# A change to a kernel

A Trainium2 kernel in raw Bass. Each change is traced through the code before it is run; then its result is given, and at the end why.

## The inputs

From the reference program:

~~~python
kernel_name = 'mk_vit_tower_d4_tok_img768_r4_6240df'
~~~

The reference program's inputs, by name, type and shape:

~~~text
x: float32 [16, 96, 96, 3]
L0_tok_W: float32 [768, 192]
L0_tok_class_emb: float32 [1, 1, 192]
L0_tok_pos_emb: float32 [1, 37, 192]
L0_attn_w_qkv: float32 [576, 192]
L0_attn_w_proj: float32 [192, 192]
L0_attn_b_proj: float32 [192]
L0_ffn_W_qkv: float32 [576, 192]
L0_ffn_b_qkv: float32 [576]
L0_ffn_W_gate: float32 [8, 192]
L0_ffn_b_gate: float32 [8]
L0_ffn_A: float32 [8, 16, 192]
L0_ffn_B_lora: float32 [8, 576, 16]
L0_ffn_W_proj: float32 [192, 192]
L0_ffn_b_proj: float32 [192]
L1_attn_Wq: float32 [192, 192]
L1_attn_Wk: float32 [192, 192]
L1_attn_bk: float32 [192]
L1_attn_Wv: float32 [192, 192]
L1_attn_bv: float32 [192]
L1_attn_gq: float32 [192]
L1_attn_gk: float32 [192]
L1_attn_Wo: float32 [192, 192]
L1_attn_bo: float32 [192]
L1_ffn_gumbel_weights: float32 [3]
L1_ffn_n1l_g: float32 [192]
L1_ffn_n1l_b: float32 [192]
L1_ffn_n1s_g: float32 [192]
L1_ffn_n1s_b: float32 [192]
L1_ffn_w_qkv: float32 [192, 576]
L1_ffn_w_proj: float32 [192, 192]
L1_ffn_b_proj: float32 [192]
L1_ffn_n2l_g: float32 [192]
L1_ffn_n2l_b: float32 [192]
L1_ffn_n2s_g: float32 [192]
L1_ffn_n2s_b: float32 [192]
L1_ffn_w_fc1: float32 [192, 768]
L1_ffn_b_fc1: float32 [768]
L1_ffn_w_fc2: float32 [768, 192]
L1_ffn_b_fc2: float32 [192]
L2_attn_w_qkv: float32 [192, 576]
L2_attn_w_proj: float32 [192, 192]
L2_attn_b_proj: float32 [192]
L2_ffn_weight_t: int8 [192, 192]
L2_ffn_bias: float32 [192]
L3_attn_w_qkv: float32 [192, 576]
L3_attn_b_qkv: float32 [576]
L3_attn_ln_gamma: float32 [192]
L3_attn_ln_beta: float32 [192]
L3_ffn_W1: float32 [8, 192, 768]
L3_ffn_b1: float32 [8, 768]
L3_ffn_W2: float32 [8, 768, 192]
L3_ffn_b2: float32 [8, 192]
L3_ffn_Wr: float32 [192, 8]
L3_ffn_br: float32 [8]
~~~

## The kernel

This version passes the check below. Parts that the changes do not touch are left out, as marked.

~~~python
import concourse.bass as bass
from concourse import mybir
from contextlib import ExitStack
B, TOK, D, H = 16, 37, 192, 12
HD = D // H
PAIRS = B // 2
GAP = 64
ROWS = GAP + TOK
T = B * TOK
HALF = D // 2
HH = H // 2
NG, HG = 4, 3
GR = HG * TOK
Q8 = 8
QT = Q8 * TOK
PATCH_K = 6
HID, MT = 768, 6
NE, RANK, TOPK = 8, 16, 2
CT = 5
TPAD = CT * 128
EPS = 1e-5
LORA_SCALE = 2.0
ACT_SCALE, EFF_SCALE = 0.02, 0.02 * 0.01
ROUND = 1.5 * 2.0 ** 23
SCALE = HD ** -0.5
SEGS = [("A_qkv", 3 * D), ("A_proj", D), ("B_qkv", 3 * D), ("B_gate", NE), ("B_down", 128), ("B_proj", D),
        ("C_qkv", 3 * D), ("C_proj", D), ("D_qkv", 3 * D), ("D_proj", D), ("D_fc1", HID),
        ("E_qkv", 3 * D), ("E_proj", D), ("G_qkv", 3 * D), ("H_gate", NE)]
SEG_DRAM, WCOLS = {}, 0
for _n, _w in SEGS:
    SEG_DRAM[_n] = WCOLS
    WCOLS += 2 * _w
LATE = SEG_DRAM["E_qkv"]
SEG_AT = {_n: (SEG_DRAM[_n] % LATE, _w) for _n, _w in SEGS}
W1_AT = WCOLS - LATE
W2_AT = W1_AT + 2 * 2 * HID
WT_COLS = W2_AT + 2 * MT * D
LOADS = [("A_qkv", "A_proj"), ("B_qkv", "B_proj"), ("C_qkv", "C_proj"), ("D_qkv", "D_fc1"), ("E_qkv", "H_gate")]
CONSTS = [("ident", 128), ("mask_k", HH), ("ones_g", 2 * HALF), ("mask_v", D), ("mask_kv", HH * (HD + 1)),
          ("tri", NE * NE), ("expand", 128), ("m96", 2 * D), ("m64", 2 * D), ("c96", 2), ("c64", 2)]
CONST_AT, CCOLS = {}, 0
for _n, _w in CONSTS:
    CONST_AT[_n] = (CCOLS, _w)
    CCOLS += _w
PARAMS = [("n1l_g", 2), ("n1l_b", 2), ("n1s_g", 2), ("n1s_b", 2), ("n2l_g", 2), ("n2l_b", 2), ("n2s_g", 2),
          ("n2s_b", 2), ("gq", 2), ("gk", 2), ("b_fc1", MT), ("b_fc2", 2), ("b1", NE * MT), ("gumbel", 3),
          ("bias_q", D), ("gamma", D), ("beta", D), ("pos", D), ("cls", D)]
PARAM_AT, PCOLS = {}, 0
for _n, _w in PARAMS:
    PARAM_AT[_n] = (PCOLS, _w)
    PCOLS += _w
LINEAR, SOFTMAX, COLUMN, POLY = "linear", "softmax", "column", "poly"
ATT = [("A", LINEAR), ("B", SOFTMAX), ("C", COLUMN), ("D", SOFTMAX), ("E", POLY), ("G", SOFTMAX)]
KIND = dict(ATT)
HAS_PROJ = "ABCDE"
DIRECT = [(0, 3), (3, 3), (6, 2)]
P8 = PAIRS // 2
VW = H * (HD + 1)
ZEROED = 8
LOADED_BY = {"A": "A_qkv", "B": "B_qkv", "C": "C_qkv", "D": "D_qkv", "E": "E_qkv"}
MLP_BR = [(0,), (0, 1, 2)]
KEEP = [D, D // 2, D // 3]
PHASES = ([("tok", "P")]
          + [("A", p) for p in ("T", "F", "M", "L", "Z", "P")]
          + [("B", p) for p in ("T", "G", "H", "F", "S", "X", "O", "P")]
          + [("C", p) for p in ("T", "K", "R", "S", "O", "P")]
          + [("D", p) for p in ("T", "F", "S", "X", "O", "P")] + [("D2", p) for p in ("T", "U", "V", "P")]
          + [("E", p) for p in ("T", "F", "S", "O", "P")]
          + [("F", p) for p in ("T", "P")]
          + [("G", p) for p in ("T", "F", "S", "X", "O", "Y")] + [("G2", "P")]
          + [("H", "T")])
LAG = 3
SCHEDULE = [(n, ph, q) for i in range(len(PHASES) + LAG) for q in range(2) if 0 <= i - LAG * q < len(PHASES)
            for n, ph in [PHASES[i - LAG * q]]]
NEXT_LN = {("tok", "P"): "A", ("A", "P"): "B", ("B", "P"): "C", ("C", "P"): "D", ("D", "P"): "D2", ("D2", "P"): "E",
           ("E", "P"): "F", ("F", "P"): "G", ("G", "Y"): "G2", ("G2", "P"): "H"}
def phase_jobs(n, ph, q):
    cs, ps = range(2 * q, 2 * q + 2), range(P8 * q, P8 * q + P8)
    kind = KIND.get(n)
    if n == "tok":
        return [("tok", c) for c in cs]
    if ph == "T":
        return [("nT", n, q, s) for s in range(2)]
    if (n, ph) == ("A", "F"):
        return [("q", n, q, s) for s in range(2)] + [("kv", p) for p in ps]
    if (n, ph) == ("A", "M"):
        return [("kvm", c, par) for c in cs for par in range(2)]
    if (n, ph) == ("A", "L"):
        return [("lo", c) for c in cs]
    if (n, ph) == ("A", "Z"):
        return [("oT", n, q, s) for s in range(2)]
    if ph == "G":
        return [("gate", q), ("a", q)]
    if ph == "H":
        return [("dT", q), ("dx", q)]
    if ph in ("F", "R"):
        return [(k, n, q, s) for s in range(2) for k in ("k", "q")]
    if ph == "K":
        return [("qk", p) for p in ps]
    if ph == "S":
        first = [("s", n, p) for p in ps] if kind == SOFTMAX else [("e", n, q, j) for j in range(3)]
        return first + [("v", n, p) for p in ps]
    if ph == "X":
        return [("t", n, p) for p in ps]
    if ph == "O":
        return [(k, n, q, s) for s in range(2) for k in (("d", "o") if kind == POLY else ("o",))]
    if ph == "U":
        return [("f1", q, 0, m) for m in range(MT)]
    if ph == "V":
        return [("f1", q, br, m) for br in MLP_BR[q][1:] for m in range(MT)] + [("f2", q, s) for s in range(2)]
    if (n, ph) == ("F", "P"):
        return [("int", c) for c in cs]
    if (n, ph) == ("G2", "P"):
        return []
    if (n, ph) == ("D2", "P") or ph == "Y":
        return [("back", n, c) for c in cs]
    assert ph == "P", (n, ph)
    return [("p", n, c) for c in cs]
def job_order():
    jobs = [j for step in SCHEDULE for j in phase_jobs(*step)]
    return jobs + [("gate", "H"), ("eT", 0), ("eT", 1)] + [("eb", c) for c in range(3)]
class Signal:
    def __init__(self, sem, events):
        self.sem, self.index, self.seen = sem, {e: i for i, e in enumerate(events)}, 0
    def inc(self, event):
        assert self.index[event] == self.seen, (event, self.seen)
        self.seen += 1
        return self.sem, 1
    def at(self, event):
        return self.sem, self.index[event] + 1
def build_tower(nc, patches, wpack, c128, consts, params, w8, b2e, w1, w2, out):
    F, FB = mybir.dt.float32, mybir.dt.bfloat16
    ALU, ACT, AX = mybir.AluOpType, mybir.ActivationFunctionType, mybir.AxisListType
    ctx = ExitStack()
    with ctx:
        def sb(name, shape, dt=F):
            return ctx.enter_context(nc.sbuf_tensor(name, shape, dt))
        def sem(name):
            return ctx.enter_context(nc.semaphore(name))
        wt = sb("weights", [128, WT_COLS])
        cst = sb("constants", [128, CCOLS])
        par = sb("parameters", [128, PCOLS])
        tokw = sb("tok_w", [128, PATCH_K, D])
        bup = sb("lora_up", [128, 3 * D])
        fc2w = sb("fc2_w", [128, MT, D])
        h = sb("h", [128, PAIRS, D])
        xn = sb("xn", [128, PAIRS, D])
        xy = sb("x2_y", [128, 2, 2, P8, D])
        x2 = [xy[:, q, 0] for q in range(2)]
        yt = [xy[:, q, 1] for q in range(2)]
        adrep = [xy[:, q].rearrange("p a c d -> p (a c d)")[:, 0:Q8 * GR].rearrange("p (i c) -> p i c", c=GR) for q in range(2)]
        nT = [sb(f"nT{s}", [97, B, GAP]) for s in range(2)]
        oT = [sb(f"oT{s}", [97, B, GAP]) for s in range(2)]
        qT = [sb(f"qT{s}", [96, T]) for s in range(2)]
        rep_raw = sb("rep", [128, 2, 2 * Q8 * GR])
        nrep = [[rep_raw[0:97, q, s * Q8 * GR:(s + 1) * Q8 * GR].rearrange("p (i c) -> p i c", c=GR) for s in range(2)] for q in range(2)]
        big = sb("arena_k", [128, 2, HH * T])
        bigf = big[:].rearrange("p q x -> p (q x)")
        kblk = [[big[0:96, q, s * HH * QT:(s + 1) * HH * QT].rearrange("p (i h k) -> p i h k", h=HH, k=TOK) for s in range(2)] for q in range(2)]
        patch = [big[:, q, 0:P8 * PATCH_K * ROWS].rearrange("p (c k t) -> p c k t", k=PATCH_K, t=ROWS) for q in range(2)]
        hid = [[big[:, q, b * MT * QT:(b + 1) * MT * QT].rearrange("p (m t) -> p m t", t=QT) for b in range(2)]
               + [rep_raw[:, q, :].rearrange("p (m t) -> p m t", t=QT)] for q in range(2)]
        hbuf = [bigf[:, b * MT * T:(b + 1) * MT * T].rearrange("p (m t) -> p m t", t=T) for b in range(2)]
        vblk_raw = sb("vblk", [128, B * NG * HALF])
        vblk = vblk_raw[0:GR].rearrange("p (i g c) -> p i g c", g=NG, c=HALF)
        ar = sb("arena_e", [128, PAIRS, H * TOK])
        et_raw = sb("et", [128, 2, NG, QT])
        et = [et_raw[0:GR, q] for q in range(2)]
        ad, dX, dispT = ([et_raw[0:r, q, x] for q in range(2)] for r, x in ((128, 0), (128, 1), (NE, 2)))
        eT = et_raw[0:NE].rearrange("p q g t -> p (q g t)")
        disp = sb("disp", [128, PAIRS, NE])
        gsm = sb("gates", [128, 4, PAIRS * NE])
# ... lines 173 to 197 left out
        PS = [ctx.enter_context(nc.psum_tensor(f"bank{b}", [128, 512], F)) for b in range(8)]
        def w(name, k, a=0, n=None):
            at, width = SEG_AT[name]
            n = width if n is None else n
            return wt[0:96 + k, at + k * width + a:at + k * width + a + n]
        def con(name, rows=128):
            at, width = CONST_AT[name]
            return cst[0:rows, at:at + width]
        def prm(name, rows=128):
            at, width = PARAM_AT[name]
            return par[0:rows, at:at + width]
# ... lines 209 to 213 left out
        def bank(j):
            return PS[where[j][0]]
        def filled(j):
            b, k = where[j]
            return bank_filled[b], k + 1
        def evacuated(j):
            b, k = where[j]
            return bank_read[b], k + 1
        def updated(name, c):
            job = {"tok": ("tok", c), "F": ("int", c), "D2": ("back", "D2", c), "G": ("back", "G", c)}.get(name, ("p", name, c))
            return g_done.at(c) if name == "G2" else evacuated(job)
        def freed(j):
            return bank_read[where[j][0]], 1
        loaded = {n: sem(f"loaded_{n}") for n in ["consts", "params", "tokw", "bup", "fc2w", "w8", "b2e"]
                  + [f"patch{c}" for c in range(2)] + [a for a, _ in LOADS]}
        lns = [e for n, ph, q in SCHEDULE for e in ([(NEXT_LN[n, ph], q)] if (n, ph) in NEXT_LN
                                                      else [("Cqk", q)] if ph == "K" else [])]
        norms = [(n, q) for n, ph, q in SCHEDULE if ph == "T" or n == "G2"]
        def steps(*which):
            return [(n, q) for n, ph, q in SCHEDULE if (n, ph) in which]
        g_done = Signal(sem("g_done"), [c for _, q in steps(("G2", "P")) for c in (2 * q, 2 * q + 1)])
        var_ready = Signal(sem("var_ready"), lns)
        rstd_ready = Signal(sem("rstd_ready"), lns)
        xn_ready = Signal(sem("xn_ready"), norms)
        rep_ready = [Signal(sem(f"rep_ready{s}"), steps(*[(n, "T") for n in "BCDEG"])) for s in range(2)]
        adrep_ready = Signal(sem("adrep_ready"), steps(("B", "H")))
        h_plus = Signal(sem("h_plus"), steps(("C", "T"), ("D", "P"), ("F", "T")))
        smax = [(n, p) for n, q in steps(*[(n, "S") for n in "BDG"]) for p in range(P8 * q, P8 * q + P8)]
# ... lines 242 to 244 left out
        direct = [(n, q, j) for n, q in steps(("C", "S"), ("E", "S")) for j in range(3)]
# ... lines 246 to 252 left out
        gates = [q for _, q in steps(("B", "G"))] + ["H"]
# ... lines 254 to 272 left out
        scratch = nc.dram_tensor("h_compact", (T, D), F).ap()
        crow = [min(128, T - 128 * c) for c in range(CT)]
        block = ctx.enter_context(nc.Block())
        def spaced(j):
            return bank(j)[0:96, :].rearrange("p (i k) -> p i k", k=GAP)[:, :, 0:TOK]
        @block.sync
        def _(sp):
# ... lines 280 to 284 left out
            sp.dma_start(b2t[:], b2e).then_inc(loaded["b2e"], 16)
            for first, last in LOADS:
                a, z = SEG_AT[first][0], SEG_AT[last][0] + 2 * SEG_AT[last][1]
                late = first == "E_qkv"
                if late:
                    for c in (1, 3):
                        sp.wait_ge(*updated("B", c))
                d = SEG_DRAM[first]
                sp.dma_start(wt[0:97, a:z], wpack[:, d:d + z - a]).then_inc(loaded[first], 16)
                if first == "A_qkv":
                    sp.dma_start(bup[:], c128[:, PATCH_K * D:PATCH_K * D + 3 * D]).then_inc(loaded["bup"], 16)
                if first == "C_qkv":
                    sp.dma_start(fc2w[:], c128[:, PATCH_K * D + 3 * D:].rearrange("p (m d) -> p m d", d=D)).then_inc(loaded["fc2w"], 16)
            for c in (1, 3):
                sp.wait_ge(*updated("D2", c))
            for b in range(2):
                sp.dma_start(w1b[:, b], w1[b]).then_inc(w1_loaded[b], 16)
                sp.dma_start(w2b[:, b], w2[b]).then_inc(w2_loaded[b], 16)
            for c in (1, 3):
                sp.wait_ge(*updated("G2", c))
            hd = scratch.rearrange("(p i k) d -> i k p d", i=2, k=TOK)
            for i in range(2):
# ... lines 307 to 321 left out
        def _(pool):
            g = nc.gpsimd
            links = [0]
            def link(ins):
                links[0] += 1
                ins.then_inc(pool_chain, 1)
                pool.wait_ge(pool_chain, links[0])
# ... lines 329 to 344 left out
            def root_qk(q):
                pool.wait_ge(*var_ready.at(("Cqk", q)))
                a = slice(2 * P8 * q, 2 * P8 * q + 2 * P8)
                link(g.tensor_scalar(rtmp[0:ROWS, a], mv_qk[0:ROWS, a, 1], EPS, None, ALU.add))
                g.tensor_tensor(rstd_qk[0:ROWS, a], rtmp[0:ROWS, a], mhalf[0:ROWS, a], ALU.pow).then_inc(*rstd_ready.inc(("Cqk", q)))
                pool.wait_ge(*rstd_ready.at(("Cqk", q)))
            def add_to_h(n, q, src):
                a = slice(P8 * q, P8 * q + P8)
                g.tensor_tensor(h[0:ROWS, a], h[0:ROWS, a], src, ALU.add).then_inc(*h_plus.inc((n, q)))
                pool.wait_ge(*h_plus.at((n, q)))
# ... lines 355 to 368 left out
            def mix_fc2(i):
                for c in range(4):
                    pool.wait_ge(*filled(("tok", c)))
                g.tensor_scalar(fc2s[i], fc2w[:, :, 0:KEEP[i]], prm("gumbel")[:, i:i + 1], None, ALU.mult).then_inc(mixed, 1)
                pool.wait_ge(mixed, i + 1)
            for n, ph, q in SCHEDULE:
                if (n, ph, q) == ("A", "F", 0):
                    mix_small()
# ... lines 377 to 404 left out
        def _(act):
# ... lines 406 to 408 left out
            def mark(ins):
                links[0] += 1
                ins.then_inc(act_chain, 1)
            def normalise(n, q):
                act.wait_ge(*rstd_ready.at((n, q)))
                for p in range(P8):
                    r = P8 * q + p
                    src, dst = (yt[q][0:ROWS, p], x2[q][0:ROWS, p]) if n in ("D2", "G2") else (h[0:ROWS, r], xn[0:ROWS, r])
                    ins = sc.activation(dst, src, ACT.Identity, scale=rstd[0:ROWS, r:r + 1], bias=nmr[0:ROWS, r:r + 1])
                    if n == "D" or p < P8 - 1:
# ... lines 419 to 427 left out
            def nt_copy(n, q):
# ... lines 429 to 431 left out
                dst = nT[0][0:96, Q8 * q:Q8 * q + Q8, 0:TOK]
                if n in ("D", "D2"):
                    ln = ("n1" if n == "D" else "n2") + ("l" if q == 0 else "s")
                    sc.activation(dst, src, ACT.Identity, bias=prm(ln + "_b", 96)[:, 0:1], scale=prm(ln + "_g", 96)[:, 0:1]).then_inc(*freed(j))
# ... lines 436 to 443 left out
            def key_blocks(n, q):
                j = ("k", n, q, 0)
                act.wait_ge(*filled(j))
                mask = maskg[:, 0] if n == "C" else con("mask_k", 96)
                src = spaced(j) if n == "C" else bank(j)[0:96, 0:QT].rearrange("p (i k) -> p i k", k=TOK)
                for x in range(HH):
                    ins = sc.activation(kblk[q][0][:, :, x], src, ACT.Copy, scale=mask[:, x:x + 1])
                    if x < HH - 1:
                        mark(ins)
                ins.then_inc(*freed(j))
            act.wait_ge(zeroed, ZEROED)
            act.wait_ge(loaded["params"], 16)
            act.wait_ge(loaded["consts"], 16)
            for n, ph, q in SCHEDULE:
                ps = range(P8 * q, P8 * q + P8)
                kind = KIND.get(n)
                if ph == "T" or n == "G2":
                    normalise(n, q)
                if ph == "T" and n != "F":
# ... lines 463 to 531 left out
            def gelus(e, i, b):
                at = PARAM_AT["b1"][0]
                src = par[:, bass.ds(at + (i * 2 + b) * MT, MT)] if e is None else par[:, at + e * MT:at + e * MT + MT]
                sc.activation(b1cur[:, b], src, ACT.Copy).then_inc(b1_ready, 1)
                act.wait_ge(b1_ready, i * 2 + (b + 1))
                if e is None:
                    act.wait_ge(fc2_done, i * 6 + (3 * (b + 1) - 6))
                for m in range(MT):
                    for c in range(2):
                        act.wait_ge(fc1_done, i * 24 + (12 * b + 2 * m + c + 1))
                        sc.activation(hbuf[b][:, m, QT * c:QT * c + QT], PS[(2 * m + c) % 4][:, 0:QT], ACT.Gelu,
                                      bias=b1cur[:, b, m:m + 1]).then_inc(gelu_done, 1)
# ... lines 544 to 549 left out
        def _(dve):
            v = nc.vector
            links = [0]
            def mark(ins):
                links[0] += 1
                ins.then_inc(dve_chain, 1)
            def settle():
                dve.wait_ge(dve_chain, links[0])
            def link(ins):
                mark(ins)
                settle()
            def moments(n, q, upd):
                for p in range(P8 * q, P8 * q + P8):
                    if p % 2 == 0:
                        dve.wait_ge(*updated(upd, p // 2))
                    mark(v.bn_stats(stats[0:ROWS, p], yt[q][0:ROWS, p % P8] if n in ("D2", "G2") else h[0:ROWS, p]))
                settle()
                for p in range(P8 * q, P8 * q + P8):
                    ins = v.bn_aggr(mv[0:ROWS, p], stats[0:ROWS, p])
                    if p < P8 * q + P8 - 1:
                        mark(ins)
                ins.then_inc(*var_ready.inc((n, q)))
            def nt_copy(n, q):
# ... lines 573 to 575 left out
                dst = nT[1][0:96, Q8 * q:Q8 * q + Q8, 0:TOK]
                if n in ("D", "D2"):
                    ln = ("n1" if n == "D" else "n2") + ("l" if q == 0 else "s")
                    v.tensor_scalar(dst, src, prm(ln + "_g", 96)[:, 1:2], prm(ln + "_b", 96)[:, 1:2],
# ... lines 580 to 588 left out
            def key_blocks(n, q):
                j = ("k", n, q, 1)
                dve.wait_ge(*filled(j))
                mask = maskg[:, 1] if n == "C" else con("mask_k", 96)
                src = spaced(j) if n == "C" else bank(j)[0:96, 0:QT].rearrange("p (i k) -> p i k", k=TOK)
                v.tensor_tensor(kblk[q][1], src.unsqueeze(2).broadcast_to([96, Q8, HH, TOK]),
                                mask.unsqueeze(1).unsqueeze(3).broadcast_to([96, Q8, HH, TOK]), ALU.mult).then_inc(*freed(j))
            def value_blocks(n, p):
                j = ("v", n, p)
                dve.wait_ge(*filled(j))
                dst = vblk[:, 2 * p:2 * p + 2].rearrange("p i g c -> p (i g c)").rearrange("p (a b c) -> p a b c", a=4, b=4)[:, :, 0:4:3]
                src = bank(j)[0:GR, 0:2 * D].rearrange("p (a b c) -> p a b c", a=4, b=2)
                v.tensor_tensor(dst, src, con("mask_v", GR)[:, 0:HALF // 2].unsqueeze(1).unsqueeze(1).broadcast_to([GR, 4, 2, HALF // 2]),
                                ALU.mult).then_inc(*freed(j))
            def score_pair(n, p):
                j = ("s", n, p)
                dve.wait_ge(*filled(j))
                sc = bank(j)[0:ROWS, 0:H * TOK].rearrange("p (h k) -> p h k", k=TOK)
                link(v.tensor_reduce(mx[0:ROWS, p], sc, AX.X, ALU.max))
                v.tensor_tensor(ar[0:ROWS, p].rearrange("p (h k) -> p h k", k=TOK), sc,
                                mx[0:ROWS, p].unsqueeze(2).broadcast_to([ROWS, H, TOK]), ALU.subtract).then_inc(*freed(j))
            def row_sums(n, p):
                dve.wait_ge(*exp_ready.at((n, p)))
                link(v.tensor_reduce(rs[0:ROWS, p, 0:H], ar[0:ROWS, p].rearrange("p (h k) -> p h k", k=TOK), AX.X, ALU.add))
                v.reciprocal(rs[0:ROWS, p, H:2 * H], rs[0:ROWS, p, 0:H]).then_inc(*sum_ready.inc((n, p)))
            def column_softmax(q, x):
                first, m = DIRECT[x]
                j = ("e", "C", q, x)
                dve.wait_ge(*filled(j))
                sc = bank(j)[0:GR, 0:m * NG * TOK].rearrange("p (a k) -> p a k", k=TOK)
                top = mx[0:GR, P8 * q + x, 0:m * NG]
                link(v.tensor_reduce(top, sc, AX.X, ALU.max))
                v.tensor_tensor(ar[0:GR, P8 * q + x, 0:m * NG * TOK].rearrange("p (a k) -> p a k", k=TOK), sc,
                                top.unsqueeze(2).broadcast_to([GR, m * NG, TOK]), ALU.subtract).then_inc(*freed(j))
            def column_norm(q, x):
                first, m = DIRECT[x]
                dve.wait_ge(*eexp.at(("C", q, x)))
                e = ar[0:GR, P8 * q + x, 0:m * NG * TOK]
                tot, inv = rs[0:GR, P8 * q + x, 0:m * NG], rs[0:GR, P8 * q + x, H:H + m * NG]
                link(v.tensor_reduce(tot, e.rearrange("p (a k) -> p a k", k=TOK), AX.X, ALU.add))
                link(v.reciprocal(inv, tot))
                v.tensor_tensor(et[q][:, :, TOK * first:TOK * (first + m)].rearrange("p g (i k) -> p i g k", k=TOK),
                                e.rearrange("p (i g k) -> p i g k", g=NG, k=TOK),
                                inv.rearrange("p (i g) -> p i g", g=NG).unsqueeze(3).broadcast_to([GR, m, NG, TOK]),
                                ALU.mult).then_inc(*et_ready.inc(("C", q, x)))
            def poly(q, x):
                first, m = DIRECT[x]
                dve.wait_ge(*evacuated(("e", "E", q, x)))
                v.tensor_scalar(et[q][:, :, TOK * first:TOK * (first + m)].rearrange("p g (i k) -> p i g k", k=TOK),
                                ar[0:GR, P8 * q + x, 0:m * NG * TOK].rearrange("p (i g k) -> p i g k", g=NG, k=TOK),
                                1.0, 0.0, ALU.add, ALU.max).then_inc(*et_ready.inc(("E", q, x)))
            def add_bank(j, dst, other):
                dve.wait_ge(*filled(j))
                v.tensor_tensor(dst, bank(j)[0:ROWS, 0:2 * D].rearrange("p (c d) -> p c d", d=D), other, ALU.add).then_inc(*freed(j))
            def gating(n, j, rows, tiles, first):
                m, g0 = tiles * NE, first * NE
                dve.wait_ge(*filled(j))
                lg = bank(j)[0:rows, 0:m].rearrange("p (c e) -> p c e", e=NE)
                top, tot, inv = (grow[0:rows, x, first:first + tiles] for x in range(3))
                link(v.tensor_reduce(top, lg, AX.X, ALU.max))
                gate, e, rank, keep = (gsm[0:rows, x, g0:g0 + m] for x in range(4))
# ... lines 650 to 657 left out
                gi = gate3.unsqueeze(3).broadcast_to([rows, tiles, NE, NE])
                slots = ar[0:rows, first:first + 2].rearrange("p c k -> p (c k)")
                above, equal = (slots[:, x * m * NE:(x + 1) * m * NE].rearrange("p (c i j) -> p c i j", i=NE, j=NE) for x in range(2))
                mark(v.tensor_tensor(above, gj, gi, ALU.is_gt))
# ... lines 662 to 666 left out
                link(v.tensor_scalar(keep, rank, TOPK - 0.5, None, ALU.is_lt))
                v.tensor_tensor(disp[0:rows, first:first + tiles].rearrange("p c e -> p (c e)"), keep, gate, ALU.mult).then_inc(*disp_ready.inc(n))
            for s in range(2):
                for t in (nT[s], oT[s]):
# ... lines 671 to 678 left out
            for n, ph, q in SCHEDULE:
# ... lines 680 to 704 left out
                        j = ("kv", p)
                        k = x2[q][0:ROWS, p % P8]
                        dve.wait_ge(*elu_exp.at(("k", p)))
                        mark(v.tensor_copy(vt[:, p % P8, :, 0:HD], bank(j)[0:ROWS, D:2 * D].rearrange("p (h e) -> p h e", e=HD)))
                        link(v.tensor_scalar(k, k, 1.0, None, ALU.min))
                        v.scalar_tensor_tensor(k, bank(j)[0:ROWS, 0:D], 0.0, k, ALU.max, ALU.add).then_inc(*freed(j))
                if ph == "M":
                    kvs = big[0:96, q, 0:P8 * 2 * VW].rearrange("p (c a x) -> p c a x", a=2, x=VW)
                    for c in cs:
                        for pr in range(2):
                            j = ("kvm", c, pr)
                            dve.wait_ge(*filled(j))
                            a = 2 * c - P8 * q
                            v.tensor_tensor(kvs[:, a:a + 2, pr].rearrange("p c (s x) -> p c s x", s=2),
                                            bank(j)[0:96, 0:2 * VW].rearrange("p (c s x) -> p c s x", c=2, s=2),
                                            con("mask_kv", 96).unsqueeze(1).unsqueeze(1).broadcast_to([96, 2, 2, VW // 2]), ALU.mult).then_inc(*freed(j))
                if ph == "L":
                    for c in cs:
                        j = ("lo", c)
                        dve.wait_ge(*filled(j))
                        src = bank(j)[0:ROWS, 0:2 * VW].rearrange("p (c e) -> p c e", e=HD + 1)
                        link(v.reciprocal(rs[0:ROWS, c], src[:, :, HD]))
                        a = 2 * c - P8 * q
                        v.tensor_tensor(yt[q][0:ROWS, a:a + 2].rearrange("p c (h e) -> p (c h) e", e=HD), src[:, :, 0:HD],
                                        rs[0:ROWS, c].unsqueeze(2).broadcast_to([ROWS, 2 * H, HD]), ALU.mult).then_inc(*freed(j))
                if ph == "Z":
                    j = ("oT", n, q, 1)
                    dve.wait_ge(*filled(j))
                    v.tensor_copy(oT[1][0:96, Q8 * q:Q8 * q + Q8, 0:TOK], spaced(j)).then_inc(*freed(j))
                if ph == "G":
                    gating(q, ("gate", q), ROWS, P8, P8 * q)
                if ph == "H":
                    j = ("dT", q)
                    dve.wait_ge(*filled(j))
                    v.tensor_copy(dispT[q].rearrange("p (i k) -> p i k", k=TOK),
                                  bank(j)[0:NE, :].rearrange("p (i k) -> p i k", k=GAP)[:, :, 0:TOK]).then_inc(*freed(j))
                    j = ("a", q)
                    dve.wait_ge(*filled(j))
                    dve.wait_ge(*evacuated(("dx", q)))
                    v.tensor_tensor(ad[q], bank(j)[:, 0:QT], dX[q], ALU.mult).then_inc(*freed(j))
                    dve.wait_ge(*evacuated(j))
                    v.tensor_copy(adrep[q].rearrange("p i (r k) -> p i r k", k=TOK),
                                  ad[q].rearrange("p (i k) -> p i k", k=TOK).unsqueeze(2).broadcast_to([128, Q8, HG, TOK])).then_inc(*adrep_ready.inc((n, q)))
                if ph == "K":
                    for p in ps:
                        dve.wait_ge(*filled(("qk", p)))
                        for a in range(2):
                            mark(v.bn_stats(stats_qk[0:ROWS, 2 * p + a], bank(("qk", p))[0:ROWS, D * a:D * a + D]))
                    settle()
                    for x in range(2 * P8 * q, 2 * P8 * q + 2 * P8):
                        ins = v.bn_aggr(mv_qk[0:ROWS, x], stats_qk[0:ROWS, x])
                        if x < 2 * P8 * (q + 1) - 1:
                            mark(ins)
                    ins.then_inc(*var_ready.inc(("Cqk", q)))
                if ph == "R":
                    dve.wait_ge(*rstd_ready.at(("Cqk", q)))
                    for p in ps:
                        j = ("qk", p)
                        for a, dst in enumerate((x2[q], yt[q])):
                            ins = v.tensor_scalar(dst[0:ROWS, p % P8], bank(j)[0:ROWS, D * a:D * a + D], mv_qk[0:ROWS, 2 * p + a, 0:1],
                                                  rstd_qk[0:ROWS, 2 * p + a:2 * p + a + 1], ALU.subtract, ALU.mult)
                            if a == 0:
                                mark(ins)
                        ins.then_inc(*freed(j))
                if ph == "F" and n != "A" or ph == "R":
                    key_blocks(n, q)
                if ph == "S":
                    if kind == SOFTMAX:
                        for p in ps:
                            score_pair(n, p)
                        for p in ps:
                            value_blocks(n, p)
                            row_sums(n, p)
                    else:
                        for x in range(3):
                            (column_softmax if n == "C" else poly)(q, x)
                        for p in ps:
                            value_blocks(n, p)
                        if n == "C":
                            for x in range(3):
                                column_norm(q, x)
                if ph == "O":
                    for s in range(2):
                        j = ("o", n, q, s)
                        o = bank(j)[0:96, 0:QT].rearrange("p (i k) -> p i k", k=TOK)
                        dst = oT[s][0:96, Q8 * q:Q8 * q + Q8, 0:TOK]
                        if kind == POLY:
                            d = ("d", n, q, s)
                            dve.wait_ge(*filled(d))
                            v.reciprocal(rd[:, q, s], bank(d)[0:96, 0:QT]).then_inc(*freed(d))
                            dve.wait_ge(*evacuated(d))
                            dve.wait_ge(*filled(j))
                            v.tensor_tensor(dst, o, rd[:, q, s].rearrange("p (i k) -> p i k", k=TOK), ALU.mult).then_inc(*freed(j))
                        elif s == 1:
                            dve.wait_ge(*filled(j))
                            v.tensor_copy(dst, o).then_inc(*freed(j))
                if (n, ph) == ("F", "T"):
                    qf = [big[0:96, q, a * QT:(a + 1) * QT] for a in range(4)]
                    for s in range(2):
                        j = ("nT", "F", q, s)
                        dve.wait_ge(*filled(j))
                        v.tensor_scalar(qf[2 * s].rearrange("p (i k) -> p i k", k=TOK), spaced(j), 1.0 / ACT_SCALE, 127.0, ALU.mult, ALU.min).then_inc(*freed(j))
                    for s in range(2):
                        dve.wait_ge(*evacuated(("nT", "F", q, s)))
                        mark(v.tensor_scalar(qf[2 * s + 1], qf[2 * s], -128.0, ROUND, ALU.max, ALU.add))
                    settle()
                    for s in range(2):
                        v.tensor_scalar(nq[:, s, Q8 * q:Q8 * q + Q8, 0:TOK], qf[2 * s + 1].rearrange("p (i k) -> p i k", k=TOK),
                                        ROUND, None, ALU.subtract).then_inc(*nq_ready.inc((q, s)))
                if ph == "V":
                    if q == 1:
                        dve.wait_ge(mixed, 3)
                    for s in range(2):
                        j = ("f2", q, s)
                        dve.wait_ge(*filled(j))
                        bias = prm("b_fc2", 96)[:, s:s + 1] if q == 0 else b2s[:, s:s + 1]
                        v.tensor_scalar(oT[s][0:96, Q8 * q:Q8 * q + Q8, 0:TOK], bank(j)[0:96, 0:QT].rearrange("p (i k) -> p i k", k=TOK),
                                        bias, None, ALU.add).then_inc(*freed(j))
                if ph in "PY" and n not in ("tok", "G2"):
                    if (n, ph) in (("C", "P"), ("D2", "P"), ("F", "P")):
                        dve.wait_ge(*h_plus.at(("D" if n == "D2" else n, q)))
                    for c in cs:
                        j = phase_jobs(n, ph, q)[c - 2 * q]
                        a = 2 * c - P8 * q
                        hc2, xn2, y2 = h[0:ROWS, 2 * c:2 * c + 2], xn[0:ROWS, 2 * c:2 * c + 2], yt[q][0:ROWS, a:a + 2]
                        if n == "F":
                            dve.wait_ge(*filled(j))
                            v.scalar_tensor_tensor(hc2, bank(j)[0:ROWS, 0:2 * D].rearrange("p (c d) -> p c d", d=D), EFF_SCALE, hc2,
                                                   ALU.mult, ALU.add).then_inc(*freed(j))
                        elif n in ("D", "G"):
                            add_bank(j, y2, xn2)
                        else:
                            add_bank(j, hc2, hc2)
                if n == "G2":
                    dve.wait_ge(*xn_ready.at((n, q)))
                    for c in cs:
                        a = x2[q][0:ROWS, 2 * c - P8 * q:2 * c - P8 * q + 2]
                        link(v.tensor_tensor(a, a, prm("gamma", ROWS).unsqueeze(1).broadcast_to([ROWS, 2, D]), ALU.mult))
                        link(v.tensor_tensor(a, a, prm("beta", ROWS).unsqueeze(1).broadcast_to([ROWS, 2, D]), ALU.add))
                        v.tensor_tensor(h[0:ROWS, 2 * c:2 * c + 2], h[0:ROWS, 2 * c:2 * c + 2], a, ALU.add).then_inc(*g_done.inc(c))
                if (n, ph) in NEXT_LN:
                    moments(NEXT_LN[n, ph], q, n)
            gating("H", ("gate", "H"), 128, CT, 0)
            for a in range(2):
                j = ("eT", a)
                dve.wait_ge(*filled(j))
                n = 512 if a == 0 else T - 512
                v.tensor_copy(eT[:, 512 * a:512 * a + n], bank(j)[0:NE, 0:n]).then_inc(*freed(j))
            dve.wait_ge(h_back, 32)
            def tiles(c):
                return (128, slice(2 * c, 2 * c + 2)) if c < 2 else (crow[-1], slice(CT - 1, CT))
            for c in range(3):
# ... lines 857 to 862 left out
            def add_expert(i, b):
                for c in range(3):
                    r, sl = tiles(c)
                    dve.wait_ge(fc2_done, i * 6 + (3 * b + c + 1))
                    for t in range(sl.start, sl.stop):
                        at = i * 2 + (b + t * NE)
                        gate = disp[:].rearrange("p c e -> p (c e)")[0:r, bass.ds(at, 1)]
                        ins = v.scalar_tensor_tensor(acc[0:r, t], PS[4 + c][0:r, (t - sl.start) * D:(t - sl.start + 1) * D],
                                                     gate, acc[0:r, t], ALU.mult, ALU.add)
                    ins.then_inc(acc_done, 1)
# ... lines 873 to 879 left out
        def _(pe):
            mm = nc.tensor.matmul
            done = [0]
            def start_job(j):
                assert order[done[0]] == j, (order[done[0]], j)
                done[0] += 1
                b, k = where[j]
                if k:
                    pe.wait_ge(bank_read[b], k)
                return PS[b]
            def end_job(j, last):
                last.then_inc(bank_filled[where[j][0]], 1)
            def wait_evacuated(*jobs):
                for j in jobs:
                    pe.wait_ge(*evacuated(j))
            def transposes(j, src, s):
                ps = start_job(j)
                for p in range(P8):
                    last = nc.tensor.transpose(ps[0:96, 128 * p:128 * p + ROWS], src[0:ROWS, p, 96 * s:96 * s + 96], ident[0:ROWS, 0:ROWS])
                end_job(j, last)
            def nt(k, q):
                return nT[k][0:96 + k, Q8 * q:Q8 * q + Q8, 0:TOK]
            def pair_cols(t, k, p):
                return t[k][0:96 + k].rearrange("p i k -> p (i k)")[:, 128 * p:128 * p + ROWS]
            def feature_job(j, seg, col, q, s, lora=False):
                ps = start_job(j)
                o = ps[0:96, 0:QT]
                for k in range(2):
                    last = mm(o, w(seg, k, col + 96 * s, 96), nt(k, q), start=(k == 0), stop=(k == 1 and not lora))
                if lora:
                    last = mm(o, bup[:, col + 96 * s:col + 96 * s + 96], ad[q], start=False, stop=True)
                end_job(j, last)
            def token_job(j, t, p, wk, n):
                ps = start_job(j)
                for k in range(2):
                    last = mm(ps[0:ROWS, 0:n], pair_cols(t, k, p), wk(k), start=(k == 0), stop=(k == 1))
                end_job(j, last)
            def value_job(n, p):
                j = ("v", n, p)
                q = p // P8
                ps = start_job(j)
                for i in range(2):
                    o = ps[0:GR, D * i:D * i + D]
                    im = 2 * (p % P8) + i
                    for k in range(2):
                        last = mm(o, nrep[q][k][0:96 + k, im], w(n + "_qkv", k, 2 * D, D), start=(k == 0), stop=(k == 1 and n != "B"))
                    if n == "B":
                        last = mm(o, adrep[q][:, im], bup[:, 2 * D:3 * D], start=False, stop=True)
                end_job(j, last)
            pe.wait_ge(loaded["tokw"], 16)
            for n, ph, q in SCHEDULE:
# ... lines 931 to 943 left out
                if ph == "T":
                    pe.wait_ge(*xn_ready.at((n, q)))
                    for s in range(2):
                        transposes(("nT", n, q, s), x2[q] if n in ("D", "D2") else xn[:, P8 * q:P8 * q + P8], s)
                    if n in LOADED_BY and q == 0:
                        pe.wait_ge(loaded[LOADED_BY[n]], 16)
# ... lines 950 to 977 left out
                                    last = mm(ps[GAP * pr:GAP * pr + m, VW * i + VW // 2 * s:VW * i + VW // 2 * (s + 1)],
                                              qT[s][:, TOK * im:TOK * im + m], kvs[:, 2 * c - P8 * q + i, pr, VW // 2 * s:VW // 2 * (s + 1)],
                                              start=True, stop=True)
                        end_job(("lo", c), last)
                if ph == "Z":
                    wait_evacuated(*[("lo", c) for c in cs])
                    for s in range(2):
                        transposes(("oT", n, q, s), yt[q], s)
                if ph == "G":
                    wait_evacuated(("nT", n, q, 0), ("nT", n, q, 1))
                    ps = start_job(("gate", q))
                    for p in range(P8):
                        for k in range(2):
                            last = mm(ps[0:ROWS, NE * p:NE * p + NE], pair_cols(nT, k, P8 * q + p), w("B_gate", k), start=(k == 0), stop=(k == 1))
                    end_job(("gate", q), last)
                    ps = start_job(("a", q))
                    for k in range(2):
                        last = mm(ps[:, 0:QT], w("B_down", k), nt(k, q), start=(k == 0), stop=(k == 1))
                    end_job(("a", q), last)
                if ph == "H":
                    pe.wait_ge(*disp_ready.at(q))
                    ps = start_job(("dT", q))
                    for p in range(P8):
                        last = nc.tensor.transpose(ps[0:NE, 128 * p:128 * p + ROWS], disp[0:ROWS, P8 * q + p], ident[0:ROWS, 0:ROWS])
                    end_job(("dT", q), last)
                    if q == 0:
                        pe.wait_ge(loaded["bup"], 16)
                    wait_evacuated(("dT", q))
                    ps = start_job(("dx", q))
                    end_job(("dx", q), mm(ps[:, 0:QT], con("expand", NE), dispT[q], start=True, stop=True))
                if ph == "K":
                    wait_evacuated(("nT", n, q, 0), ("nT", n, q, 1))
                    for p in ps8:
                        token_job(("qk", p), nT, p, lambda k: w("C_qkv", k, 0, 2 * D), 2 * D)
                if ph == "R":
                    wait_evacuated(*[("qk", p) for p in ps8])
                    for s in range(2):
                        transposes(("k", n, q, s), yt[q], s)
                        transposes(("q", n, q, s), x2[q], s)
                if ph == "F" and n != "A":
                    wait_evacuated(("nT", n, q, 0), ("nT", n, q, 1))
                    if n == "B":
                        wait_evacuated(("a", q))
                    for s in range(2):
                        feature_job(("k", n, q, s), n + "_qkv", D, q, s, lora=(n == "B"))
                        feature_job(("q", n, q, s), n + "_qkv", 0, q, s, lora=(n == "B"))
                if ph == "S":
                    wait_evacuated(*[(a, n, q, s) for s in range(2) for a in "kq"])
                    if kind == SOFTMAX:
                        for p in ps8:
                            j = ("s", n, p)
                            ps = start_job(j)
                            for i in range(2):
                                im = 2 * p + i
                                m = GAP if i == 0 else TOK
                                for s in range(2):
                                    last = mm(ps[GAP * i:GAP * i + m, HH * TOK * s:HH * TOK * s + HH * TOK], qT[s][:, TOK * im:TOK * im + m],
                                              kblk[q][s][:, im % Q8].rearrange("p h k -> p (h k)"), start=True, stop=True)
                            end_job(j, last)
                    else:
                        for x, (first, m) in enumerate(DIRECT):
                            j = ("e", n, q, x)
                            ps = start_job(j)
                            for i in range(m):
                                im = first + i
                                for g in range(NG):
                                    c = (NG * i + g) * TOK
                                    last = mm(ps[0:GR, c:c + TOK], kblk[q][g // 2][:, im, HG * (g % 2):HG * (g % 2) + HG].rearrange("p h k -> p (h k)"),
                                              qT[g // 2][:, QT * q + TOK * im:QT * q + TOK * im + TOK], start=True, stop=True)
                            end_job(j, last)
                    for s in range(2):
                        pe.wait_ge(*rep_ready[s].at((n, q)))
                    if n == "B":
                        pe.wait_ge(*adrep_ready.at((n, q)))
                    for p in ps8:
                        value_job(n, p)
                if ph == "X":
                    for p in ps8:
                        j = ("t", n, p)
                        pe.wait_ge(*prob_ready.at((n, p)))
                        ps = start_job(j)
                        for g in range(NG):
                            last = nc.tensor.transpose(ps[0:GR, 128 * g:128 * g + ROWS], ar[0:ROWS, p, GR * g:GR * g + GR], ident[0:ROWS, 0:ROWS])
                        end_job(j, last)
                if ph == "O":
                    wait_evacuated(*[("v", n, p) for p in ps8])
                    if kind == SOFTMAX:
                        wait_evacuated(*[("t", n, p) for p in ps8])
                    else:
                        pe.wait_ge(*et_ready.at((n, q, 2)))
                    for s in range(2):
                        if kind == POLY:
                            ps = start_job(("d", n, q, s))
                            for gg in range(2):
                                last = mm(ps[0:96, 0:QT], con("ones_g", GR)[:, HALF * gg:HALF * gg + HALF], et[q][:, 2 * s + gg], start=(gg == 0), stop=(gg == 1))
                            end_job(("d", n, q, s), last)
                        ps = start_job(("o", n, q, s))
                        for i in range(Q8):
                            for gg in range(2):
                                last = mm(ps[0:96, TOK * i:TOK * i + TOK], vblk[:, Q8 * q + i, 2 * s + gg], et[q][:, 2 * s + gg, TOK * i:TOK * i + TOK],
                                          start=(gg == 0), stop=(gg == 1))
                        end_job(("o", n, q, s), last)
                if ph in "UV":
                    if ph == "U":
                        wait_evacuated(("nT", n, q, 0), ("nT", n, q, 1))
                    for br in MLP_BR[q][:1] if ph == "U" else MLP_BR[q][1:]:
                        for m in range(MT):
                            j = ("f1", q, br, m)
                            ps = start_job(j)
                            r = min(96, KEEP[br])
                            for k in range(2 if br == 0 else 1):
                                last = mm(ps[:, 0:QT], w("D_fc1", k, 128 * m, 128)[0:r], nT[k][0:r, Q8 * q:Q8 * q + Q8, 0:TOK],
                                          start=(k == 0), stop=(k == 1 or br > 0))
                            end_job(j, last)
                if ph == "V":
                    wait_evacuated(*[("f1", q, br, m) for br in MLP_BR[q] for m in range(MT)])
                    pe.wait_ge(*((mixed, 3) if q else (loaded["fc2w"], 16)))
                    for s in range(2):
                        ps = start_job(("f2", q, s))
                        steps = []
                        for br in MLP_BR[q]:
                            n_c = min(96, KEEP[br] - 96 * s)
                            if n_c > 0:
                                wsrc = fc2s[br] if q else fc2w
                                steps += [(ps[0:n_c, 0:QT], wsrc[:, m, 96 * s:96 * s + n_c], hid[q][br][:, m]) for m in range(MT)]
                        steps = steps[0:MT - 1] + steps[MT:] + steps[MT - 1:MT]
                        for x, (o, a, b) in enumerate(steps):
                            last = mm(o, a, b, start=(x == 0), stop=(x == len(steps) - 1))
                        end_job(("f2", q, s), last)
                if (n, ph) == ("F", "P"):
                    if q == 0:
                        pe.wait_ge(wconv, 1)
                    pe.wait_ge(*nq_ready.at((q, 1)))
                    for c in cs:
                        ps = start_job(("int", c))
                        for i in range(2):
                            for k in range(2):
                                last = mm(ps[0:ROWS, D * i:D * i + D], nq[:, k].rearrange("p i k -> p (i k)")[:, 128 * (2 * c + i):128 * (2 * c + i) + ROWS],
                                          w8b[:, k], start=(k == 0), stop=(k == 1))
                        end_job(("int", c), last)
                elif ph == "Y" or (n, ph) == ("D2", "P"):
                    wait_evacuated(*[("o", n, q, s) if ph == "Y" else ("f2", q, s) for s in range(2)])
                    for c in cs:
# ... lines 1121 to 1158 left out
            wait_evacuated(("eb", 0), ("eb", 1), ("eb", 2))
            def fc1(i, b, first=False):
                pe.wait_ge(w1_loaded[b], i * 16 + 16)
                for m in range(MT):
                    for c in range(2):
                        x = 2 * m + c
                        if not (first and x < 4):
                            pe.wait_ge(gelu_done, i * 24 + (12 * b + x - 3))
                        ps = PS[x % 4]
                        for k in range(2):
                            last = mm(ps[:, 0:QT], w1b[:, b, k, 128 * m:128 * m + 128], xc[0:96, k, QT * c:QT * c + QT], start=(k == 0), stop=(k == 1))
                        last.then_inc(fc1_done, 1)
            def fc2(i, b, first=False):
                pe.wait_ge(w2_loaded[b], i * 16 + 16)
                pe.wait_ge(gelu_done, i * 24 + 12 * (b + 1))
                if not first:
                    pe.wait_ge(acc_done, i * 6 + 3 * b)
                for c in range(3):
                    for x in range(2 if c < 2 else 1):
                        t = 2 * c + x
                        for m in range(MT):
                            last = mm(PS[4 + c][0:crow[t], D * x:D * x + D], hbuf[b][:, m, 128 * t:128 * t + crow[t]], w2b[:, b, m],
                                      start=(m == 0), stop=(m == MT - 1))
                    last.then_inc(fc2_done, 1)
            fc1(0, 0, first=True)
            fc1(0, 1)
            fc2(0, 0, first=True)
            with pe.Fori(1, NE // 2) as i:
                fc1(i, 0)
# ... lines 1188 to 1191 left out
def kernel(**inputs):
# ... lines 1193 to 1198 left out
    def ktiles(wm, bias=None):
        n = wm.shape[1]
        o = np.zeros((97, 2, n), f32)
        o[0:96] = wm.reshape(2, 96, n).transpose(1, 0, 2)
        if bias is not None:
            o[96, 1] = bias
        return o.reshape(97, 2 * n)
# ... lines 1206 to 1218 left out
    P = 16
# ... lines 1220 to 1228 left out
    def cput(o, table, name, val):
        at, width = table[name]
        val = np.asarray(val, f32)
        o[0:val.shape[0], at:at + width] = val.reshape(val.shape[0], width)
# ... lines 1233 to 1275 left out
    args = [nc.dram_tensor(k, v.shape, _mybir.dt.from_np(v.dtype), kind="ExternalInput").ap() for k, v in arrays.items()]
    args.append(nc.dram_tensor("out_0", (T, D), _mybir.dt.float32, kind="ExternalOutput").ap())
# ... lines 1278 to 1281 left out
~~~

## The check

Each version is built for the chip and then run in the instruction-level simulator with its race detector on. The run must end, and the outputs must be finite and agree with the reference within bounds. A version can fail by a data race, a semaphore race, a deadlock, NaN or inf, wrong values, a read of memory that it has not written, or a refusal by the build. The simulator fills memory that was never written with NaN and refuses most reads of bytes that still belong to an earlier tile.

## Change 1, to the kernel above

~~~diff
--- before.py
+++ after.py
@@ -62,16 +62,19 @@
 KEEP = [D, D // 2, D // 3]
 PHASES = ([("tok", "P")]
           + [("A", p) for p in ("T", "F", "M", "L", "Z", "P")]
-          + [("B", p) for p in ("T", "G", "H", "F", "S", "X", "O", "P")]
-          + [("C", p) for p in ("T", "K", "R", "S", "O", "P")]
-          + [("D", p) for p in ("T", "F", "S", "X", "O", "P")] + [("D2", p) for p in ("T", "U", "V", "P")]
-          + [("E", p) for p in ("T", "F", "S", "O", "P")]
+          + [("B", p) for p in ("T", "G", "H", "F", "S", "W", "X", "O", "P")]
+          + [("C", p) for p in ("T", "K", "R", "S", "W", "O", "P")]
+          + [("D", p) for p in ("T", "F", "S", "W", "X", "O", "P")] + [("D2", p) for p in ("T", "U", "V", "P")]
+          + [("E", p) for p in ("T", "F", "S", "W", "O", "P")]
           + [("F", p) for p in ("T", "P")]
-          + [("G", p) for p in ("T", "F", "S", "X", "O", "Y")] + [("G2", "P")]
+          + [("G", p) for p in ("T", "F", "S", "W", "X", "O", "Y")] + [("G2", "P")]
           + [("H", "T")])
-LAG = 3
-SCHEDULE = [(n, ph, q) for i in range(len(PHASES) + LAG) for q in range(2) if 0 <= i - LAG * q < len(PHASES)
-            for n, ph in [PHASES[i - LAG * q]]]
+ORDER = ("010011010101010011010101010101010011010101010100110101010101001010101010101010110011001101010101010101")
+SCHEDULE, _at = [], [0, 0]
+for _q in map(int, ORDER):
+    SCHEDULE.append(PHASES[_at[_q]] + (_q,))
+    _at[_q] += 1
+assert _at == [len(PHASES)] * 2
 NEXT_LN = {("tok", "P"): "A", ("A", "P"): "B", ("B", "P"): "C", ("C", "P"): "D", ("D", "P"): "D2", ("D2", "P"): "E",
            ("E", "P"): "F", ("F", "P"): "G", ("G", "Y"): "G2", ("G2", "P"): "H"}
 def phase_jobs(n, ph, q):
@@ -99,7 +102,9 @@
         return [("qk", p) for p in ps]
     if ph == "S":
         first = [("s", n, p) for p in ps] if kind == SOFTMAX else [("e", n, q, j) for j in range(3)]
-        return first + [("v", n, p) for p in ps]
+        return first
+    if ph == "W":
+        return [("v", n, p) for p in ps]
     if ph == "X":
         return [("t", n, p) for p in ps]
     if ph == "O":
@@ -772,17 +777,18 @@
                     if kind == SOFTMAX:
                         for p in ps:
                             score_pair(n, p)
-                        for p in ps:
-                            value_blocks(n, p)
-                            row_sums(n, p)
+                            if p > ps[0]:
+                                row_sums(n, p - 1)
+                        row_sums(n, ps[-1])
                     else:
                         for x in range(3):
                             (column_softmax if n == "C" else poly)(q, x)
-                        for p in ps:
-                            value_blocks(n, p)
                         if n == "C":
                             for x in range(3):
                                 column_norm(q, x)
+                if ph == "W":
+                    for p in ps:
+                        value_blocks(n, p)
                 if ph == "O":
                     for s in range(2):
                         j = ("o", n, q, s)
@@ -1045,6 +1051,7 @@
                                     last = mm(ps[0:GR, c:c + TOK], kblk[q][g // 2][:, im, HG * (g % 2):HG * (g % 2) + HG].rearrange("p h k -> p (h k)"),
                                               qT[g // 2][:, QT * q + TOK * im:QT * q + TOK * im + TOK], start=True, stop=True)
                             end_job(j, last)
+                if ph == "W":
                     for s in range(2):
                         pe.wait_ge(*rep_ready[s].at((n, q)))
                     if n == "B":
~~~

### Trace

1. The diff, hunk by hunk.
   - `PHASES`: a "W" phase enters B, C, D, E and G after "S".
   - `LAG` and its comprehension go. `ORDER` builds `SCHEDULE`, which sets the program order of PE, DVE, ACT and Pool, the event lists of the `Signal`s and `job_order()`.
   - `phase_jobs`: the "v" jobs move from S to W, which moves jobs over PSUM banks.
   - DVE: `row_sums` runs inside S, one pair behind `score_pair`. `column_norm` follows the column scores. `value_blocks` moves to W. Touched: `mx`, `rs`, `ar`, `et`, `vblk`.
   - PE: the `rep_ready`/`adrep_ready` waits and `value_job` sit under `if ph == "W":`.

2. Does `ORDER` satisfy its assert? The phases are tok 1, A 6, B 9, C 7, D 7, D2 4, E 6, F 2, G 7, G2 1, H 1, which is 51. The string in tens is 0100110101 0101001101 0101010101 0100110101 0101010011 0101010101 0010101010 1010101011 0011001101 0101010101 01. That is 102 digits with 5+5+5+5+5+5+4+6+5+5+1 = 51 ones. `assert _at == [len(PHASES)] * 2` holds.

3. The order that results at the start: tok0 tok1 AT0 AF0 AT1 AF1 AM0 AM1 AL0 AL1 AZ0 AZ1 AP0 AP1 BT0 BG0 BT1 BG1 BH0 BH1 BF0 BF1 BS0 BS1 BW0 BW1 BX0 BX1 BO0 BO1 BP0 BP1 CT0 CK0 CT1 CK1 CR0 CR1 CS0 CS1. The halves are at most two phases apart here, where before they were three apart.

4. Do the job asserts hold? PE S now emits only `("s", n, p)` or `("e", n, q, x)`, and PE W emits `("v", n, p)` for the four pairs. `phase_jobs` returns the same lists, so `assert order[done[0]] == j` holds for these. `sum_ready` and `et_ready` increments stay inside S, pair by pair or x by x. The printed `smax` and `direct` lists run over S steps in that order.

5. Can `row_sums` in S stall? On DVE q=0 runs score_pair(0), score_pair(1), row_sums(0), score_pair(2), row_sums(1), score_pair(3), row_sums(2), row_sums(3). Each `row_sums` waits `exp_ready` of a pair whose subtract has already been issued. The exponentials on ACT lie in left-out lines. Nothing printed makes pair p's exponential need a later pair, so no cycle is shown.

6. Is `rs` shared between halves? `("lo", c)` uses `rs[0:ROWS, c]`, so half 1 uses rows 2 and 3, which `row_sums` of B half 0 writes. AL1 and AZ1 precede BS0 on PE, and AZ1 has `wait_evacuated(*[("lo", c) for c in cs])`. The later score fill and its exp chain therefore order the old reads before the new writes. Within C, `column_norm` closes each reduction and reciprocal with `link`.

7. Does W lose a wait? `value_job` still follows `pe.wait_ge(*rep_ready[s].at((n, q)))` and, for B, `adrep_ready`. O still has `wait_evacuated(*[("v", n, p) for p in ps8])`. For C and E, O waits `et_ready` at x=2, whose increments are earlier in DVE program order. These close.

8. Do the overlaid weights stay ordered? The load at `E_qkv` covers columns 0 to 2704, that is A through `B_gate`. It waits `updated("B", c)` for c = 1 and 3, after both halves' P. The BW matmuls precede those P jobs on PE. It closes.

9. Which banks are held past their own phase? The "a" job is freed only in H. After a0 come nT1 twice, gate1, a1, dT0, dx0: dx0 is the sixth later job. In BH0 the DVE needs `dx`, then frees a0. Six later jobs fit the other seven banks, so G/H closes under rotation over eight banks.

10. The second holder is K. DVE in K only marks `bn_stats`; its sole printed release of a "qk" bank is `ins.then_inc(*freed(j))` in R. So CK0 leaves four banks occupied until CR0. Formerly K0 and R0 had only BO1's two jobs between them, and K1 and R1 only two jobs of C P0, so at most six jobs were open in a row.

11. Now CK0, CT1, CK1, CR0 follow each other. Numbered from qk 0, the jobs are qk 0-3 at positions 0-3, nT C half 1 at 4 and 5, and qk 4-7 at 6, 7, 8, 9. Eight qk results must be held together before CR0 frees any. Two transposes sit in between.

12. Can the third qk of half 1 get a bank? `PS` has eight banks and `start_job` does `pe.wait_ge(bank_read[b], k)`. Lines 209 to 213, which fill `where`, are left out. With jobs placed in rotation over eight banks, position 8 lands on the bank of qk 0, and position 9 on that of qk 1. PE then waits for a release that DVE issues only in CR0.

13. Can DVE reach CR0? Its stream has CK1 first: `for p in ps: dve.wait_ge(*filled(("qk", p)))` for p = 4, 5, 6, 7. Position 8 is p = 6, which PE has not started. DVE waits for PE, and PE waits for DVE's later R phase. That is a cycle on every timing, as both streams are in order. The Trainium skill states that engines run their own instruction streams and meet only through semaphores, so nothing breaks it.

14. Could another placement avoid it? Only one that puts p = 6 and p = 7 on the two nT banks or otherwise skips the held ones: exactly eight banks for eight held results. The printed lines show no such accounting of long-held jobs; `job_order()` gives a flat list and `where` a bank and count per job. This remains the one open point.

15. The remaining places: DT0 DF0 DT1 DF1 and later pairs free their banks within the phase, and `big`, `x2`, `yt`, `nrep`, `et` are split by q, so a shorter lag adds no shared bytes there. Pool and ACT branches are partly left out.

16. Weighing: no printed data hazard survives, and the S/W split is consistent. The strongest fault is the CK0/CK1 pair demanding all eight banks with two transposes between, ending in a mutual wait of PE and DVE. A hang is forecast; a pass would rest on the unseen placement in `where`.

Verdict before the run: it deadlocks (chance of passing: 35 in 100).

### Result

The version deadlocked.

~~~text
DeadlockException: Deadlock detected!
simulate(): machine quiescent with 43 timeline(s) still parked — deadlock:
  core 0 I-1569: parked on SemWait { wait: SyncWait { sync_type: semaphore, id: 106, ant_name: Some("bank6_filled"), wait_mode: sem_ge_imm, wait_value: Some(13), wait_reg: None }, receive_overhead_ns: 7 }
  core 0 I-266: parked on SemWait { wait: SyncWait { sync_type: semaphore, id: 131, ant_name: Some("var_ready"), wait_mode: sem_ge_imm, wait_value: Some(8), wait_reg: None }, receive_overhead_ns: 35 }
[cut]
~~~

## Trying a fix

Steps 11 to 13 found it. `bank6_filled` at 13 is rotation job 102, `("qk", 6)`; `("qk", 0)`, job 94, holds bank 6. `var_ready` at 8 is `("Cqk", 1)`, which Pool awaits. `ORDER` must put CR0 before CK1.

~~~diff
--- before.py
+++ after.py
@@ -70,5 +70,5 @@
           + [("G", p) for p in ("T", "F", "S", "W", "X", "O", "Y")] + [("G2", "P")]
           + [("H", "T")])
-ORDER = ("010011010101010011010101010101010011010101010100110101010101001010101010101010110011001101010101010101")
+ORDER = ("010011010101010011010101010101010010110101010100110101010101001010101010101010110011001101010101010101")
 SCHEDULE, _at = [], [0, 0]
 for _q in map(int, ORDER):
~~~

The order becomes CT0 CK0 CT1 CR0 CK1 CR1. CR0 needs only `("Cqk", 0)`; at most four qk and two nT banks are open before it, and PE waits for all four releases before its transposes. The swap keeps 51 digits per half and the order of the `Signal` events. No other printed phase pair holds eight banks. The left-out Pool and ACT branches, and phases from C onward that the hang hid, remain the risk; a pass is likelier. Chance of passing: 77 in 100.

The patched version passed the check.

The run confirms that moving CR0 ahead of CK1 removes the hang; the patched version was not run on a chip. The patch cures the fault, keeps the S/W split and gives up CK1 ahead of CR0. "`ORDER` must put CR0 before CK1" is too strong: with CT0 CT1 CK0 CK1 CR0 the eight held results would take eight different banks. "rotation" rests on left-out lines that fill `where`. No other printed place needs mending.

## Why change 1 failed

The rule comes from the code: `start_job` refills a bank only after its release, and that release must not lie behind a wait for the same refill. The old schedule kept two jobs, not six, between one half's K and its R. A chip would hang too (not run): the waits are real semaphores, and the Trainium skill's page on debugging hangs lists unsatisfiable waits as a cause.

The trace in hindsight. The forecast was right. Steps 10 to 13 decided it and hold. Step 12 assumed rotation because the lines that fill `where` are left out; the exact fit of the message's count settles step 14's open doubt. Step 5 rested on left-out ACT lines; the patched version passed with `row_sums` still in S. The trace named no second fault, and the run of the patched version showed none.

To carry over. When a change reorders phases over rotating PSUM banks, count the jobs issued between a result's fill and the phase that releases it, and check that no refill of that bank comes first in an in-order stream that the release depends on.
